# A change to a kernel

A Trainium2 kernel in raw Bass. Each change is traced through the code before it is run; then its result is given, and at the end why.

## The inputs

The reference program's inputs, by name, type and shape:

~~~text
L0_attn_x: float32 [8, 1024, 128]
L0_attn_W_disp: float32 [128, 256]
L0_attn_W_val: float32 [128, 128]
L0_attn_rel_pos_emb: float32 [64, 16]
L0_attn_W_strain: float32 [16, 16]
L0_attn_W_pos: float32 [16, 16]
L0_attn_W_bond: float32 [16, 1]
L0_attn_W_dmg: float32 [16, 16]
L0_attn_b_dmg: float32 [16]
L0_attn_W_dmg_out: float32 [16, 1]
L0_attn_b_dmg_out: float32 [1]
L0_attn_W_cproj: float32 [128, 128]
L0_ffn_router_w: float32 [160, 128]
L0_ffn_expert_bias: float32 [160]
L0_ffn_w_gate: float32 [160, 64, 128]
L0_ffn_w_down: float32 [160, 128, 64]
L0_ffn_w_gate_shared: float32 [64, 128]
L0_ffn_w_down_shared: float32 [128, 64]
~~~

## The kernel

This version passes the check below. Parts that the changes do not touch are left out, as marked.

~~~python
from collections import namedtuple
from contextlib import ExitStack
import concourse.bass as bass
from concourse import mybir
F32 = mybir.dt.float32
BF16 = mybir.dt.bfloat16
I32 = mybir.dt.int32
U32 = mybir.dt.uint32
ALU = mybir.AluOpType
ACT = mybir.ActivationFunctionType
AX = mybir.AxisListType
P = 128
NEG = -1.0e30
LN_EPS = 1e-5
GATE_EPS = 1e-9
ROUTED_SCALE = 2.5
FAR = -1.0e9
TOPK = 8
POOL_ITEMS = (3,)
Programs = namedtuple("Programs", "sync gpsimd scalar vector tensor")
BIASED = (6, 14)
def moe_attention_layer(nc, x, w_dispT, w_val, relT, w_strain, w_pos, w_bond, w_dmg, b_dmg,
                        w_dmg_out, b_dmg_out, w_cproj, router_wT, expert_bias, w_expert,
                        w_gate_sharedT, w_down_sharedT, out):
    B, T, C = x.shape
    D, E = relT.shape[1], relT.shape[0]
    H = w_dispT.shape[0] // E
    HS = C // H
    NE = router_wT.shape[1]
    I = w_gate_sharedT.shape[1]
    HG = 2
    HH = H // HG
    TC = 512
    CB = T // TC
    NCH = B * CB
    J = TC // P
    NBLK = NCH * J
    NTOK = B * T
    PAD = D
    SW = TC + PAD
    NTILE = NTOK * TOPK // P + NE
    NSLOT = NTILE * P
    TB = 4
    NBATCH = NTILE // TB
    ZR = NSLOT // NCH // P
    BUF = 8
    BANDW = P * HH
    HALF = P // 2
    assert C == P and HH * E == P and D == HALF and NTILE % (BUF * TB) == 0
    with ExitStack() as ctx:
        def dram(name, shape, dt=F32):
            return nc.dram_tensor(name, shape, dt).ap()
        def sem(name):
            return ctx.enter_context(nc.semaphore(name))
# ... lines 55 to 65 left out
        def chunk_rows(t, it):
            return t[bass.ds(it * TC, TC), :].rearrange("(j p) c -> p j c", p=P)
        held = sem("held")
        def some(n):
            return not isinstance(n, int) or n > 0
        def peeled(e, n, body):
            body(0)
            with e.Fori(1, n) as i:
                body(i)
        def ahead(e, n, body):
            body(0)
            with e.Fori(1, n - 1) as i:
                body(i)
            body(n - 1, last=True)
        def sb(name, shape, dt=F32, c=ctx):
            return c.enter_context(nc.sbuf_tensor(name, shape, dt))
        ident = sb("ident", [P, P])
        gates_all = sb("gates_all", [P, NBLK * TOPK])
        slots_all = sb("slots_all", [P, NBLK * TOPK])
# ... lines 85 to 106 left out
        with ExitStack() as c:
# ... lines 108 to 116 left out
            psw = c.enter_context(nc.psum_tensor("psw", [P, 5, 512], F32))
# ... lines 118 to 124 left out
            with nc.Block() as block:
# ... lines 126 to 147 left out
                def _(pool):
# ... lines 149 to 153 left out
                    pool.affine_select(out=bm[:], in_=bm[:], compare_op=ALU.is_ge, fill=0.0, base=E - 1,
                                       pattern=[[E, HH]], channel_multiplier=-1).then_inc(blockmask_ready, 1)
                    pool.memset(ident[:], 0.0).then_inc(pool_step, 1)
                    pool.memset(mask_sb[:], 0.0).then_inc(pool_step, 1)
                    pool.memset(tri[:], 1.0)
# ... lines 159 to 161 left out
                    pool.affine_select(out=mask_sb[:], in_=mask_sb[:], compare_op=ALU.is_ge, fill=NEG,
                                       base=-(D - 1), pattern=[[1, D]], channel_multiplier=1).then_inc(pool_step, 1)
                    pool.affine_select(out=ident[:], in_=ident[:], compare_op=ALU.not_equal, fill=1.0, base=0,
                                       pattern=[[-1, P]], channel_multiplier=1)
                    pool.affine_select(out=tri[:], in_=tri[:], compare_op=ALU.is_gt, fill=0.0, base=0,
# ... lines 167 to 193 left out
                def _(pe):
                    pe.wait_ge(loaded, 16 * 15)
                    for ty in range(2):
                        pe.wait_ge(bd_ready, ty + 1)
                        for g in range(HG):
                            pe.matmul(psw[:, ty * HG + g, 0:P], wdT[:, g, :], bd[:, ty, :], start=True, stop=True)
                    pe.matmul(psw[:, 4, 0:D], wpos_sb[:], rel_sb[:], start=True, stop=True).then_inc(w1_done, 1)
        with ExitStack() as c:
# ... lines 202 to 224 left out
            ps_t = c.enter_context(nc.psum_tensor("ps_t", [P, TC], F32))
            ps_s = c.enter_context(nc.psum_tensor("ps_s", [P, 2, TC], F32))
            ps_v = c.enter_context(nc.psum_tensor("ps_v", [P, J, C], F32))
            ps_r = c.enter_context(nc.psum_tensor("ps_r", [P, 2, 512], F32))
            ps_h = c.enter_context(nc.psum_tensor("ps_h", [P, TC], F32))
            ps_y = c.enter_context(nc.psum_tensor("ps_y", [P, J, C], F32))
# ... lines 231 to 243 left out
            STEPS = 3 * J + 10
            def rank_ps(j):
                return ps_r[:, j // 2, (j % 2) * NE:(j % 2 + 1) * NE]
            with nc.Block() as block:
                @block.sync
                def _(sp):
                    def load(it, u):
                        sp.dma_start(xin[:, u], chunk_rows(x_rows, it)).then_inc(x_loaded[u], 16)
# ... lines 252 to 276 left out
                    def root(it):
                        pool.wait_ge(var_ready, it + 1)
                        pool.tensor_tensor(rstd[:], ve[:], mhalf[:], ALU.pow).then_inc(rstd_ready, 1)
# ... lines 280 to 302 left out
                    def copy_turned(it):
                        act.wait_ge(xt_done, it + 1)
                        act.activation(xT[:], ps_t[:], ACT.Copy).then_inc(xt_copied, 1)
# ... lines 306 to 325 left out
                def _(pe):
                    def turn(it):
                        if some(it):
                            pe.wait_ge(xt_copied, it)
                        for j in range(J):
                            pe.wait_ge(xn_ready, J * it + j + 1)
                            t = pe.transpose(ps_t[:, j * P:(j + 1) * P], xn[:, j, :], ident[:])
                        t.then_inc(xt_done, 1)
                    def body(it, last=False):
# ... lines 335 to 373 left out
                    def stats(it, loads, u):
                        if some(16 * loads):
                            dve.wait_ge(x_loaded[u], 16 * loads)
                        for j in range(J):
                            dve.bn_stats(st6[:, j, :], xin[:, u, j, :]).then_inc(stats_ready, 1)
                        dve.wait_ge(stats_ready, 2 * J * it + J)
                        dve.sem_inc(held, 1)
                        for j in range(J):
                            dve.bn_aggr(mv[:, j, :], st6[:, j, :]).then_inc(stats_ready, 1)
                        dve.wait_ge(stats_ready, 2 * J * it + 2 * J)
                        dve.tensor_scalar(ve[:], mv[:, :, 1], LN_EPS, None, ALU.add).then_inc(var_ready, 1)
                    def norm(it, u):
                        dve.wait_ge(rstd_ready, it + 1)
                        if some(16 * it):
                            dve.wait_ge(stored["xn"], 16 * it)
                        if some(it):
                            dve.wait_ge(xt_done, it)
                        for j in range(J):
                            dve.tensor_scalar(xn[:, j, :], xin[:, u, j, :], mv[:, j, 0:1], rstd[:, j:j + 1],
                                              ALU.subtract, ALU.mult).then_inc(xn_ready, 1)
# ... lines 394 to 482 left out
                    def then(ins):
                        nonlocal n
                        n += 1
                        ins.then_inc(place_step, 1)
                        if some(n):
                            dve.wait_ge(place_step, n)
# ... lines 489 to 507 left out
                def _(sp):
                    sp.wait_ge(tiles_known, 1)
                    sp.dma_start(tile_expert_dram.rearrange("o (g p) -> p (o g)", p=P), tei[:], allow_slow_non_contiguous=True)\
                        .then_inc(te_stored, 16)
        NS = J * TOPK
        with ExitStack() as c:
            slot_moved, slot_sorted = sem("slot_moved"), sem("slot_sorted")
            with nc.Block() as block:
                @block.sync
                def _(sp):
                    sp.wait_ge(te_stored, 16)
                @block.vector
                def _(dve):
                    def move(it):
                        ranks = ranks_all[:, it * J:(it + 1) * J, :]
                        dve.tensor_tensor(ranks, ranks, carry[:].unsqueeze(1).to_broadcast([P, J, NE]), ALU.add)\
                            .then_inc(slot_moved, 1)
                    move(0)
                    for it in range(NCH):
                        if it + 1 < NCH:
                            move(it + 1)
                        dve.wait_ge(slot_moved, it + 1)
                        for j in range(it * J, (it + 1) * J):
                            last = dve.max(slots_all[:, j * TOPK:(j + 1) * TOPK], ranks_all[:, j, :])
                        last.then_inc(slot_sorted, 1)
                    dve.wait_ge(slot_sorted, NCH)
        routing.close()
        start.close()
        NI = 16
        CH = 4
        NSTEP = 2 * NCH
        win_loaded = [sem(f"win_loaded{g}") for g in range(HG)]
        sub_dve, sub_pool, gelu_done, item_done = sem("sub_dve"), sem("sub_pool"), sem("gelu_done"), sem("item_done")
        tanh_done, logits_in = sem("tanh_done"), sem("logits_in")
        turned, tokens_in, max_in, exped = sem("turned"), sem("tokens_in"), sem("max_in"), sem("exped")
        o_scale, o_scaled, o_turned = sem("o_scale"), sem("o_scaled"), sem("o_turned")
        band_out, band_in, band_turned, band_copied = sem("band_out"), sem("band_in"), sem("band_turned"), sem("band_copied")
        av_done, v_loaded, v_spread = sem("av_done"), sem("v_loaded"), sem("v_spread")
        mask_loaded, part_loaded = sem("mask_loaded"), sem("part_loaded")
        o_copied, cproj_done, y_copied = sem("o_copied"), sem("cproj_done"), sem("y_copied")
        y_ready, y_stored = sem("y_ready"), sem("y_stored")
        v_zeroed = sem("v_zeroed")
        here_done = sem("here_done")
        rows_in, slots_here = sem("rows_in"), sem("slots_here")
        scattered = [sem(f"scattered{u}") for u in range(2)]
        gates_here, base_in = sem("gates_here"), sem("base_in")
        gathered = [sem(f"gathered{j}") for j in range(J)]
        weighed, routed_summed, acc_added = sem("weighed"), sem("routed_summed"), sem("acc_added")
        routed_stored = sem("routed_stored")
        te_in = sem("te_in")
        rows_loaded = [sem(f"rows_loaded{u}") for u in range(BUF)]
        experts_loaded = [sem(f"experts_loaded{u}") for u in range(BUF)]
        experts_loaded_pool = [sem(f"experts_loaded_pool{u}") for u in range(BUF)]
        ys_stored = [sem(f"ys_stored{u}") for u in range(BUF)]
        rows_turned, rows_copied, up_done = sem("rows_turned"), sem("rows_copied"), sem("up_done")
        gate_done, hidden_done, down_done = sem("gate_done"), sem("hidden_done"), sem("down_done")
        ys_ready = sem("ys_ready")
        u_dve = sb("u_dve", [P, 4, 8, TC])
        u_pool = sb("u_pool", [P, 2, 8, TC])
        s_win = sb("s_win", [P, HG, 2, SW])
        tanh_sb = sb("tanh_sb", [P, 2, TC])
        lg = sb("lg", [P, 2, CH, TC])
        ml = sb("ml", [P, J, D, HH])
        mx = sb("mx", [P, J, HH])
        oinv = sb("oinv", [P, J, HH])
        o_sb = sb("o_sb", [P, J, C])
        band = sb("band", [P, J, BANDW])
        at_sb = sb("at_sb", [P, 2, 4, P])
        v_raw = sb("v_raw", [P, 2 * J, C])
        v_one = sb("v_one", [P, 2 * J, H, HS + 1])
        mask_t = sb("mask_t", [P, D])
        oT_sb = sb("oT_sb", [P, TC])
        part_t = sb("part_t", [P, J, C])
        y_sb = sb("y_sb", [P, J, C])
        slot_now = sb("slot_now", [P, 2, NS], U32)
        xr = sb("xr", [P, 2, J, C])
        yg = sb("yg", [P, NS, C])
        gate_now = sb("gate_now", [P, 2, NS])
        acc = sb("acc", [P, 2, J, C])
        te_sb = sb("te_sb", [1, 6 * P], I32)
        self_gelu = sb("self_gelu", [P, 2])
        self_ready = sem("self_ready")
        ps_4 = ctx.enter_context(nc.psum_tensor("ps_4", [P, 4, TC], F32))
        ps_here = ctx.enter_context(nc.psum_tensor("ps_here", [P, 2, TC], F32))
        ps_2 = ctx.enter_context(nc.psum_tensor("ps_2", [P, 2, TC], F32))
        ps_l, ps_d = ps_4[:, 0:2], ps_4[:, 2]
        ps_acc = ps_4[:, 3].rearrange("p (j c) -> p j c", j=J)
        ps_u = ps_2[:, 0]
        ps_o = ps_2[:, 1, 0:J * HH * (HS + 1)].rearrange("p (j h e) -> p j h e", j=J, h=HH)
        def attention(half):
            first, end = half * NSTEP // 2, (half + 1) * NSTEP // 2
            it0 = first // 2
            biased = ((), BIASED)[half]
            chunk0 = (1 - half) * NCH // 2 - it0
            on_pool = POOL_ITEMS
            NP = len(on_pool)
            dve_of = [sum(q % 4 not in on_pool for q in range(n + 1)) for n in range(NI)]
            pool_of = [n + 1 - dve_of[n] for n in range(NI)]
            ND, NPI = dve_of[-1], pool_of[-1]
            def steps(e, step):
                for s, st in enumerate((("i", "ies", "iesa", "iesat"), ("isa", "iesaty", "iesat", "iesaty"))[half], first):
                    step(s, s // 2, s % 2, st)
                with e.Fori(it0 + 2, it0 + NCH // 2 - 1) as it:
                    for par in range(2):
                        step(it * 2 + par, it, par, ("iesat", "iesaty")[par])
                for s, st in enumerate((("iesat", "iesaty", "et"), ("iesat", "iesaty", "esat", "aty", "t", "y"))[half],
                                       end - 2):
                    step(s, s // 2, s % 2, st)
            def offsets(n):
                return n // 4, 16 * (n // 4) + 8 * (n % 4 // 2), n % 2
            def distances(n):
                return 7 if n >= 14 else 8
            def windows(par, ty, d0, nd):
                row = s_win[:, par, ty, d0 + 1:d0 + 1 + TC]
                return bass.AP(row.tensor, row.offset, [list(row.ap[0]), [1, nd], [1, TC]])
            def item_buffer(n):
                if n % 4 in on_pool:
                    return u_pool[:, (pool_of[n] - 1) % 2]
                return u_dve[:, (dve_of[n] - 1) % 4]
            def buffer_free(n):
                if n % 4 in on_pool:
                    return n + 1 - 8 // NP
                return max(m for m in range(-NI, n) if m % 4 not in on_pool
                           and (m // NI * ND + dve_of[m % NI]) == dve_of[n] - 4) + 1
            def sync(sp):
                def load_windows(b, tc, it, par):
                    if some(it):
                        if some(ND * (2 * it + par - 1)):
                            sp.wait_ge(sub_dve, ND * (2 * it + par - 1))
                            sp.sem_inc(held, 1)
                        if some(NPI * (2 * it + par - 1)):
                            sp.wait_ge(sub_pool, NPI * (2 * it + par - 1))
                            sp.sem_inc(held, 1)
                    for ty in range(2):
                        sp.dma_start(s_win[:, par, ty, :],
                                     s_dram[ty * HG + par, bass.ds(b, 1), :, bass.ds(tc * TC, SW)]
                                     .rearrange("b p t -> p (b t)")).then_inc(win_loaded[par], 16)
                def load_chunk(b, tc, it):
                    if some(4 * it):
                        sp.wait_ge(turned, 8 * it)
                    sp.dma_start(mask_t[:], mask_dram[bass.ds(tc, 1)].rearrange("n p d -> p (n d)"))\
                        .then_inc(mask_loaded, 16)
                    if some(it):
                        sp.wait_ge(v_spread, it)
                    for w in range(2 * J):
                        sp.dma_start(v_raw[:, w, :],
                                     val_dram[bass.ds(b, 1), bass.ds(tc * TC + w * HALF + 1, P), :]
                                     .rearrange("b p c -> p (b c)")).then_inc(v_loaded, 16)
                def band_trip(u):
                    sp.wait_ge(exped, u + 1)
                    sp.sem_inc(held, 1)
                    if some(16 * u):
                        sp.wait_ge(band_in, 16 * u)
                        sp.sem_inc(held, 1)
                    for h in range(2):
                        first = band_dram[0, :, h * HALF:(h + 1) * HALF, :]
                        skewed = bass.AP(first.tensor, first.offset,
                                         [[BANDW + HH, HALF], [P * BANDW, J], [1, D * HH]])
                        sp.dma_start(skewed, ml[h * HALF:(h + 1) * HALF].rearrange("p j d h -> p j (d h)"))\
                            .then_inc(band_out, 16)
                    sp.wait_ge(band_out, 32 * u + 32)
                    sp.sem_inc(held, 1)
# ... lines 670 to 672 left out
                def late(it):
                    return it >= NCH // 2 if isinstance(it, int) else half == 1
                def rows_of(it):
                    if late(it):
                        return chunk_rows(out_rows, it - NCH // 2)
                    return chunk_rows(part_dram, it + NCH // 2)
                def load_part(it):
                    if some(16 * it):
                        sp.wait_ge(y_stored, 16 * it)
                        sp.sem_inc(held, 1)
                    if late(it):
                        if some(16 * (it - it0 + 1)):
                            sp.wait_ge(routed_stored, 16 * (it - it0 + 1))
                            sp.sem_inc(held, 1)
                    sp.dma_start(part_t[:], rows_of(it))\
                        .then_inc(part_loaded, 16)
                def store_y(it):
                    sp.wait_ge(y_ready, it + 1)
                    sp.sem_inc(held, 1)
                    sp.dma_start(rows_of(it), y_sb[:]).then_inc(y_stored, 16)
                def load_rows(it, par):
                    s = 2 * it + par
                    if some(16 * NS * it):
                        sp.wait_ge(scattered[par], 16 * NS * it)
                        sp.sem_inc(held, 1)
                    if some(16 * s):
                        sp.wait_ge(rows_in, 16 * s)
                        sp.sem_inc(held, 1)
                    sp.dma_start(xr[:, par], chunk_rows(xn_dram, s)).then_inc(rows_in, 16)
                def store_routed(t, par):
                    if some(2 * (t - 1)):
                        sp.wait_ge(acc_added, 2 * (t - 1))
                        sp.sem_inc(held, 1)
                    if some(16 * (t - 2)):
                        sp.wait_ge(routed_stored, 16 * (t - 2))
                        sp.sem_inc(held, 1)
                    sp.dma_start(chunk_rows(out_rows, t - 2), acc[:, par]).then_inc(routed_stored, 16)
                def load_base(t, par):
                    if some(16 * (t - 2) if some(t - 2) else 0):
                        sp.wait_ge(routed_stored, 16 * (t - 2) if some(t - 2) else 0)
                        sp.sem_inc(held, 1)
                    if some(16 * (t - 1)):
                        sp.wait_ge(base_in, 16 * (t - 1))
                        sp.sem_inc(held, 1)
                    sp.dma_start(acc[:, 1 - par], chunk_rows(part_dram, t - 1)).then_inc(base_in, 16)
                def routed(it, par):
                    if half == 0:
                        if not late(it):
                            load_rows(it, par)
                        return
                    t = 2 * it + par - first
                    if some(t - 1):
                        store_routed(t, par)
                    if some(t):
                        load_base(t, par)
# ... lines 728 to 748 left out
                if half == 0:
                    chunk(0, 0, NCH // 2, rest=False)
                    for u in range(2):
                        sp.wait_ge(scattered[u], 16 * NS * (NCH // 2))
                    return
                store_routed(NCH, 0)
                load_base(NCH, 0)
                band_trip(end - 2)
                band_trip(end - 1)
                store_routed(NCH + 1, 1)
                sp.wait_ge(routed_stored, 16 * NCH)
                for it in (NCH - 2, NCH - 1):
                    load_part(it)
                    store_y(it)
                sp.wait_ge(y_stored, 16 * NCH)
            def gpsimd(pool):
                if half == 0:
                    pool.memset(v_one[:], 1.0).then_inc(v_zeroed, 1)
                    pool.wait_ge(v_zeroed, 1)
                def spread(it):
                    pool.wait_ge(v_loaded, 16 * 2 * J * (it + 1))
                    if some(16 * it):
                        pool.wait_ge(av_done, 16 * it)
                        pool.sem_inc(held, 1)
                    pool.tensor_copy(v_one[:, :, :, 0:HS], v_raw[:].rearrange("p w (h e) -> p w h e", h=H))\
                        .then_inc(v_spread, 1)
                def route(s, par, j):
                    pool.wait_ge(slots_here, s + 1)
                    pool.sem_inc(held, 1)
                    if half == 0:
                        pool.wait_ge(rows_in, 16 * (s + 1))
                        pool.sem_inc(held, 1)
                        for i in range(j * TOPK, (j + 1) * TOPK):
                            pool.indirect_dma_start(
                                xslot_dram, bass.IndirectOffsetOnAxis(ap=slot_now[:, par, i:i + 1], axis=0),
                                xr[:, par, j, :], None).then_inc(scattered[par], 16)
                    else:
                        if some(s - first):
                            pool.wait_ge(routed_summed, 2 * (s - first - 1) + j // 2 + 1)
                            pool.sem_inc(held, 1)
                        for i in range(j * TOPK, (j + 1) * TOPK):
                            pool.indirect_dma_start(
                                yg[:, i, :], None, yslot_dram,
                                bass.IndirectOffsetOnAxis(ap=slot_now[:, par, i:i + 1], axis=0)).then_inc(gathered[j], 16)
                def step(s, it, par, st):
                    for n in range(NI):
                        cgrp, d0, ty = offsets(n)
                        if "i" in st and n % 4 in on_pool:
                            if pool_of[n] == 1:
                                pool.wait_ge(win_loaded[par], 32 * it + 32)
                            if some(NI * s + buffer_free(n)):
                                pool.wait_ge(item_done, NI * s + buffer_free(n))
                            pool.tensor_tensor(
                                item_buffer(n)[:, 0:distances(n)], windows(par, ty, d0, distances(n)),
                                s_win[:, par, ty, PAD:PAD + TC].unsqueeze(1).to_broadcast([P, distances(n), TC]),
                                ALU.subtract).then_inc(sub_pool, 1)
                        if "y" in st and n == 12:
                            if some(it - 1):
                                pool.wait_ge(y_copied, it - 1)
                            if some(16 * (it - 1)):
                                pool.wait_ge(part_loaded, 16 * (it - 1))
                            pool.tensor_tensor(y_sb[:], y_sb[:], part_t[:], ALU.add).then_inc(y_ready, 1)
                        if "i" in st and n % 4 == 3:
                            route(s, par, n // 4)
                        if "a" in st and n == 7 and par == 0:
                            spread(it - 1)
                steps(pool, step)
            def scalar(act):
                def bring(s, it, par):
                    if half == 0:
                        if some(16 * NS * it):
                            act.wait_ge(scattered[par], 16 * NS * it)
                            act.sem_inc(held, 1)
                    else:
                        if some(2 * (s - first - 1)):
                            act.wait_ge(weighed, 2 * (s - first - 1))
                            act.sem_inc(held, 1)
                    act.activation(slot_now[:, par], slots_all[:, bass.ds((s - first) * NS, NS)], ACT.Copy)\
                        .then_inc(slots_here, 1)
                def gates(s, par):
                    if some(2 * (s - first - 1)):
                        act.wait_ge(weighed, 2 * (s - first - 1))
                    act.activation(gate_now[:, par], gates_all[:, bass.ds((s - first) * NS, NS)], ACT.Copy)\
                        .then_inc(gates_here, 1)
                def step(s, it, par, st):
                    for n in range(NI):
                        cgrp, d0, ty = offsets(n)
                        if "i" in st and n == 0 and isinstance(s, int) and s == first:
                            bring(s, it, par)
                        if half == 1 and "i" in st and n == 6:
                            gates(s, par)
                        if n % 4 == 1 and ("i" in st if n > 1 else "e" in st):
                            k = 4 * s + cgrp - 1
                            act.wait_ge(item_done, 4 * k + 4)
                            if some(k - 1):
                                act.wait_ge(logits_in, k - 1)
                            act.activation(tanh_sb[:, (cgrp - 1) % 2], ps_d[:], ACT.Tanh,
                                           bias=hbout[:], scale=0.5).then_inc(tanh_done, 1)
                        if "i" in st:
                            if n % 4 in on_pool:
                                if some(NPI * s + pool_of[n]):
                                    act.wait_ge(sub_pool, NPI * s + pool_of[n])
                            else:
                                if some(ND * s + dve_of[n]):
                                    act.wait_ge(sub_dve, ND * s + dve_of[n])
                            u = item_buffer(n)[:, 0:distances(n)]
                            if n in biased:
                                for d in range(distances(n)):
                                    last = act.activation(u[:, d, :], u[:, d, :], ACT.Gelu,
                                                          bias=rpos[:, d0 + d:d0 + d + 1])
                                last.then_inc(gelu_done, 1)
                            elif ty:
                                act.activation(u, u, ACT.Gelu, bias=bdmg_sb[:]).then_inc(gelu_done, 1)
                            else:
                                act.activation(u, u, ACT.Gelu).then_inc(gelu_done, 1)
                        if n == 9 and "i" in st and (not isinstance(s, int) or s + 1 < end):
                            bring(s + 1, it + par, 1 - par)
                        if "s" in st and n == 12:
                            act.wait_ge(tokens_in, 4 * s)
                            act.activation(ml[:], ml[:], ACT.Exp).then_inc(exped, 1)
                        for k, u in ((n - 9, s - 2) if n >= 9 and "a" in st else (0, None),
                                     (7, s - 3) if n == 0 and "t" in st else (0, None)):
                            if u is not None:
                                act.wait_ge(band_turned, 8 * u + k + 1)
                                if some(8 * u + k - 1):
                                    act.wait_ge(av_done, 8 * u + k - 1)
                                act.activation(at_sb[:, k % 2].rearrange("p i t -> p (i t)"), ps_u[:], ACT.Copy)\
                                    .then_inc(band_copied, 1)
                        if "y" in st and n == 2:
                            act.wait_ge(o_turned, it - 1)
                            act.activation(oT_sb[:], ps_u[:], ACT.Copy).then_inc(o_copied, 1)
                        if "y" in st and n == 4:
                            if some(it - 1):
                                act.wait_ge(cproj_done, it - 1)
                            if some(16 * (it - 2)):
                                act.wait_ge(y_stored, 16 * (it - 2))
                            act.activation(y_sb[:].rearrange("p j c -> p (j c)"), ps_u[:], ACT.Copy)\
                                .then_inc(y_copied, 1)
                if half == 0:
                    act.activation(self_gelu[:, 0:1], rpos[:, D - 1:D], ACT.Gelu)
                    act.activation(self_gelu[:, 1:2], bdmg_sb[:], ACT.Gelu).then_inc(self_ready, 1)
                steps(act, step)
            def vector(dve):
                def weigh(t, old, pair):
                    if pair == 0:
                        dve.wait_ge(gates_here, t)
                    for j in (2 * pair, 2 * pair + 1):
                        dve.wait_ge(gathered[j], 16 * TOPK * t)
                    rows = slice(2 * pair * TOPK, (2 * pair + 2) * TOPK)
                    dve.tensor_tensor(yg[:, rows, :], yg[:, rows, :],
                                      gate_now[:, old, rows].unsqueeze(2).to_broadcast([P, 2 * TOPK, C]),
                                      ALU.mult).then_inc(weighed, 1)
                def add_base(t, old, pair):
                    dve.wait_ge(routed_summed, 2 * (t - 1) + pair + 1)
                    if pair == 0:
                        dve.wait_ge(base_in, 16 * t)
                    dve.tensor_tensor(acc[:, old, 2 * pair:2 * pair + 2, :], ps_acc[:, 2 * pair:2 * pair + 2, :],
                                      acc[:, old, 2 * pair:2 * pair + 2, :], ALU.add).then_inc(acc_added, 1)
                def step(s, it, par, st):
                    for n in range(NI):
                        cgrp, d0, ty = offsets(n)
                        if half == 1 and "s" in st and n == 3 and some(s - first):
                            add_base(s - first, 1 - par, 0)
                            weigh(s - first, 1 - par, 1)
                        if "i" in st and n % 4 not in on_pool:
                            if dve_of[n] == 1:
                                dve.wait_ge(win_loaded[par], 32 * it + 32)
                                dve.wait_ge(here_done, s + 1)
                            if some(NI * s + buffer_free(n)):
                                dve.wait_ge(item_done, NI * s + buffer_free(n))
                            here = ps_here[:, ty, :]
                            if ty or n in biased:
                                last = dve.tensor_tensor(item_buffer(n)[:, 0:distances(n)],
                                                         windows(par, ty, d0, distances(n)),
                                                         here.unsqueeze(1).to_broadcast([P, distances(n), TC]),
                                                         ALU.subtract)
                            else:
                                for d in range(distances(n)):
                                    last = dve.scalar_tensor_tensor(
                                        out=item_buffer(n)[:, d, :], in0=s_win[:, par, ty, d0 + d + 1:d0 + d + 1 + TC],
                                        scalar=rpos[:, d0 + d:d0 + d + 1], in1=here, op0=ALU.add, op1=ALU.subtract)
                            last.then_inc(sub_dve, 1)
                        if n % 4 == 0 and ("i" in st if n > 4 else "e" in st):
                            k = 4 * s + cgrp - 2
                            dve.wait_ge(tanh_done, k + 1)
                            if n > 4:
                                if some(4 * (s - 1)):
                                    dve.wait_ge(turned, 4 * (s - 1))
                            dve.scalar_tensor_tensor(out=lg[:, par if n > 4 else 1 - par, (cgrp - 2) % 4, :],
                                                     in0=tanh_sb[:, (cgrp - 2) % 2], scalar=-5.0,
                                                     in1=ps_l[:, (cgrp - 2) % 2], op0=ALU.mult,
                                                     op1=ALU.add).then_inc(logits_in, 1)
                        if "s" in st and 8 <= n <= 11:
                            j = n - 8
                            dve.wait_ge(turned, 4 * (s - 1) + j + 1)
                            logit = ps_u[:].rearrange("p (d h) -> p d h", h=HH)
                            dve.tensor_reduce(mx[:, j, :], logit.rearrange("p d h -> p h d"), AX.X, ALU.max)\
                                .then_inc(max_in, 1)
                            if j == 0 and some(32 * (s - 1)):
                                dve.wait_ge(band_out, 32 * (s - 1))
                            dve.wait_ge(max_in, 4 * (s - 1) + j + 1)
                            dve.tensor_tensor(ml[:, j], logit, mx[:, j, :].unsqueeze(1).to_broadcast([P, D, HH]),
                                              ALU.subtract).then_inc(tokens_in, 1)
                        if half == 1 and "s" in st and n == 11 and some(s - first):
                            add_base(s - first, 1 - par, 1)
                        if half == 1 and "i" in st and n == 11:
                            weigh(s - first + 1, par, 0)
                        if "t" in st and n == 6:
                            dve.wait_ge(av_done, 8 * (s - 2))
                            dve.reciprocal(oinv[:], ps_o[:, :, :, HS]).then_inc(o_scale, 1)
                            if par == 1 and some(it - 1 if "y" in st else 0):
                                dve.wait_ge(o_turned, it - 1 if "y" in st else 0)
                            dve.wait_ge(o_scale, s - 2)
                            dve.tensor_tensor(
                                o_sb[:, :, (1 - par) * HALF:(2 - par) * HALF].rearrange("p j (h e) -> p j h e", h=HH),
                                ps_o[:, :, :, 0:HS], oinv[:].unsqueeze(3).to_broadcast([P, J, HH, HS]),
                                ALU.mult).then_inc(o_scaled, 1)
                if half == 1:
                    dve.wait_ge(down_done, NBATCH)
                    for u in range(BUF):
                        dve.wait_ge(ys_stored[u], 16 * (NBATCH // BUF))
                steps(dve, step)
            def tensor(pe):
                def values(u, k, itu, h0):
                    j = k // 2
                    if k == 0:
                        pe.wait_ge(v_spread, itu + 1)
                        if some(u):
                            pe.wait_ge(o_scaled, u)
                    pe.wait_ge(band_copied, 8 * u + k + 1)
                    for i in range(4):
                        h = 4 * (k % 2) + i
                        for half in range(2):
                            tokens = slice(half * HALF, (half + 1) * HALF)
                            last = pe.matmul(ps_o[tokens, j, h, :], at_sb[:, k % 2, i, tokens],
                                             v_one[:, 2 * j + half, h0 + h, :], start=True, stop=True)
                    last.then_inc(av_done, 1)
                def here(s, it, par):
                    if some(ND * s):
                        pe.wait_ge(sub_dve, ND * s)
                    pe.wait_ge(win_loaded[par], 32 * it + 32)
                    for ty in range(2):
                        last = pe.matmul(ps_here[:, ty, :], ident[:], s_win[:, par, ty, PAD:PAD + TC],
                                         start=True, stop=True)
                    last.then_inc(here_done, 1)
                def sum_routed(t, pair):
                    pe.wait_ge(weighed, 2 * (t - 1) + pair + 1)
                    if some(2 * (t - 1) + pair - 1):
                        pe.wait_ge(acc_added, 2 * (t - 1) + pair - 1)
                    picked = yg[:].rearrange("p (j k) c -> p j k c", j=J)
                    for k in range(TOPK):
                        last = pe.matmul(ps_acc[:, 2 * pair:2 * pair + 2, :], ident[:],
                                         picked[:, 2 * pair:2 * pair + 2, k, :],
                                         start=(k == 0), stop=(k == TOPK - 1))
                    last.then_inc(routed_summed, 1)
                def step(s, it, par, st):
                    more = "i" in st and (not isinstance(s, int) or s + 1 < end)
                    for n in range(NI):
                        cgrp, d0, ty = offsets(n)
                        if "i" in st:
                            if n % 4 == 0:
                                if some(4 * s + cgrp - 1):
                                    pe.wait_ge(logits_in, 4 * s + cgrp - 1)
                            if n % 4 == 1:
                                if some(4 * s + cgrp):
                                    pe.wait_ge(tanh_done, 4 * s + cgrp)
                            pe.wait_ge(gelu_done, NI * s + n + 1)
                            for d in range(8):
                                q, g = (d0 + d) % 16 // 4, d % 4
                                logit = ps_d if ty else ps_l[:, cgrp % 2]
                                terms = item_buffer(n)[:, d, :] if d < distances(n) else \
                                    self_gelu[:, ty:ty + 1].to_broadcast([P, TC])
                                last = pe.matmul(logit[32 * g:32 * g + 32, :], wsel[:, ty, q, :], terms,
                                                 start=(q == 0), stop=(q == 3))
                            last.then_inc(item_done, 1)
                        if half == 1 and "s" in st and n == 2 and some(s - first):
                            sum_routed(s - first, 1)
                        if half == 1 and "i" in st and n == 11:
                            sum_routed(s - first + 1, 0)
                        if more and n == 12:
                            here(s + 1, it + par, 1 - par)
                        if "t" in st and n < 2:
                            values(s - 3, 6 + n, it - 1 if par else it - 2, HH - HH * par)
                        if "y" in st and n == 1:
                            if some(s - 3):
                                pe.wait_ge(o_scaled, s - 3)
                            if some(8 * (s - 2) if "t" in st or "a" in st else 8 * (s - 3)):
                                pe.wait_ge(band_copied, 8 * (s - 2) if "t" in st or "a" in st else 8 * (s - 3))
                            for j in range(J):
                                last = pe.transpose(ps_u[:, j * P:(j + 1) * P], o_sb[:, j, :], ident[:])
                            last.then_inc(o_turned, 1)
                        if "y" in st and n == 3:
                            if some(it - 1):
                                pe.wait_ge(o_copied, it - 1)
                            for j in range(J):
                                last = pe.matmul(ps_u[:, j * P:(j + 1) * P], oT_sb[:, j * P:(j + 1) * P], wc_sb[:],
                                                 start=True, stop=True)
                            last.then_inc(cproj_done, 1)
                        if "s" in st and 4 <= n <= 7:
                            j = n - 4
                            if j == 0:
                                if some(4 * s):
                                    pe.wait_ge(logits_in, 4 * s)
                                if "y" in st:
                                    pe.wait_ge(y_copied, it - 1)
                                if "t" in st:
                                    if some(8 * (s - 2)):
                                        pe.wait_ge(band_copied, 8 * (s - 2))
                            if some(4 * (s - 1) + j):
                                pe.wait_ge(tokens_in, 4 * (s - 1) + j)
                            if j == 0:
                                pe.wait_ge(mask_loaded, 16 * ((it if par else it - 1) + 1))
                                pe.matmul(ps_u[:].rearrange("p (d h) -> p d h", h=HH), ident[:],
                                          mask_t[:].unsqueeze(2).to_broadcast([P, D, HH]), start=True, stop=False)
                            for g in range(CH):
                                tokens = lg[:, 1 - par, g, j * P:(j + 1) * P]
                                logit = ps_u[:, P * g:P * g + P].rearrange("p (q g h) -> p g q h", g=4, h=HH)
                                if j == 0:
                                    last = pe.matmul(logit, tokens, ident[:], start=False, stop=(g == CH - 1))
                                else:
                                    last = pe.transpose(logit, tokens, ident[:])
                            last.then_inc(turned, 1)
                        if "a" in st and n >= 8:
                            k = n - 8
# ... lines 1073 to 1081 left out
                            for i in range(4):
                                last = pe.transpose(ps_u[:, i * P:(i + 1) * P],
                                                    band[:, k // 2, 4 * (k % 2) + i:BANDW:HH], ident[:])
                            last.then_inc(band_turned, 1)
                            if k >= 2:
                                values(s - 2, k - 2, it - 1, HH * par)
                if half == 1:
                    pe.wait_ge(ys_ready, NBATCH)
                here(first, it0, 0)
                if half == 0:
                    pe.wait_ge(self_ready, 1)
                steps(pe, step)
            return Programs(sync, gpsimd, scalar, vector, tensor)
        def experts():
            xs, we, ys = (u_dve[:, b].rearrange("p b (i c) -> p b i c", c=C) for b in range(3))
            xsT, sg, hs = (u_pool[:, 0, 2 * b:2 * b + 2, :] for b in range(3))
            ps_x, ps_e = ps_here, ps_2
            ps_z = ps_4[:].rearrange("p (u h) f -> p u h f", u=2)
            def slot_rows(t, n):
                return t[bass.ds(n * TB * P, TB * P), :].rearrange("(i p) c -> p i c", p=P)
            def batches(e, stages):
                def step(k, u):
                    for lag, stage in stages:
                        kk, uu = (k, u - lag) if u >= lag else (k - 1, u - lag + BUF)
                        if some(kk + 1) and some(NBATCH // BUF - kk if isinstance(kk, int) else 1):
                            stage(BUF * kk + uu, kk, uu)
# ... lines 1108 to 1114 left out
            def load_experts(e, loaded_by, n, k, u, tiles):
                if some(n - (BUF - 1)):
                    e.wait_ge(down_done, n - (BUF - 1))
                    e.sem_inc(held, 1)
                for i in tiles:
                    row = e.value_load(te_sb[0:1, bass.ds(n * TB + i, 1)], min_val=0, max_val=NE - 1)
                    e.dma_start(we[:, u, i, :], w_expert[bass.ds(row, 1)].rearrange("e p f -> p (e f)"))\
                        .then_inc(loaded_by[u], 16)
            def sync(sp):
                sp.dma_start(te_sb[:], tile_expert_dram).then_inc(te_in, 16)
                sp.wait_ge(te_in, 16)
                sp.wait_ge(item_done, NI * NSTEP // 2)
                def load(n, k, u):
                    if some(n - (BUF - 1)):
                        sp.wait_ge(rows_turned, n - (BUF - 1))
                    sp.dma_start(xs[:, u], slot_rows(xslot_dram, n)).then_inc(rows_loaded[u], 16)
                    load_experts(sp, experts_loaded, n, k, u, (0, 1))
                batches(sp, [(0, load)])
            def tensor(pe):
                def turn(n, k, u):
                    pe.wait_ge(rows_loaded[u], 16 * k + 16)
                    if some(n - 1):
                        pe.wait_ge(rows_copied, n - 1)
                    for i in range(TB):
                        last = pe.transpose(ps_x[:, u % 2, i * P:(i + 1) * P], xs[:, u, i, :], ident[:])
                    last.then_inc(rows_turned, 1)
                def up(n, k, u):
                    pe.wait_ge(experts_loaded[u], 16 * (TB - 1) * (k + 1))
                    pe.wait_ge(experts_loaded_pool[u], 16 * (k + 1))
                    pe.wait_ge(rows_copied, n + 1)
                    if some(n - 1):
                        pe.wait_ge(hidden_done, n - 1)
                    for i in range(TB):
                        for half in range(2):
                            last = pe.matmul(ps_e[half * I:(half + 1) * I, u % 2, i * P:(i + 1) * P],
                                             we[:, u, i, 0:I], xsT[:, u % 2, i * P:(i + 1) * P],
                                             start=True, stop=True)
                    last.then_inc(up_done, 1)
                def down(n, k, u):
                    pe.wait_ge(hidden_done, n + 1)
                    if some(n - 1):
                        pe.wait_ge(ys_ready, n - 1)
                    for i in range(TB):
                        for half in range(2):
                            rows = slice(half * I, (half + 1) * I)
                            last = pe.matmul(ps_z[:, u % 2, half, i * I:(i + 1) * I],
                                             hs[rows, u % 2, i * P:(i + 1) * P], we[rows, u, i, I:2 * I],
                                             start=True, stop=True)
                    last.then_inc(down_done, 1)
# ... lines 1164 to 1172 left out
                def copy_rows(n, k, u):
                    act.wait_ge(rows_turned, n + 1)
                    if some(n - 1):
                        act.wait_ge(up_done, n - 1)
                    act.activation(xsT[:, u % 2], ps_x[:, u % 2], ACT.Copy).then_inc(rows_copied, 1)
                def gate(n, k, u):
                    act.wait_ge(up_done, n + 1)
                    if some(n - 1):
                        act.wait_ge(hidden_done, n - 1)
                    act.activation(sg[:, u % 2], ps_e[:, u % 2], ACT.Sigmoid).then_inc(gate_done, 1)
                def load(n, k, u):
                    load_experts(act, experts_loaded, n, k, u, (2,))
# ... lines 1185 to 1188 left out
                def hidden(n, k, u):
                    dve.wait_ge(gate_done, n + 1)
                    if some(n - 1):
                        dve.wait_ge(down_done, n - 1)
                    dve.tensor_tensor(hs[:, u % 2], sg[:, u % 2], ps_e[:, u % 2], ALU.mult).then_inc(hidden_done, 1)
                def copy_out(n, k, u):
                    dve.wait_ge(down_done, n + 1)
                    if some(16 * k):
                        dve.wait_ge(ys_stored[u], 16 * k)
                    dve.tensor_copy(ys[:, u].rearrange("p i (h c) -> p h i c", h=2),
                                    ps_z[:, u % 2, :, 0:TB * I].rearrange("p h (i c) -> p h i c", i=TB))\
                        .then_inc(ys_ready, 1)
                batches(dve, [(0, hidden), (1, copy_out)])
            def gpsimd(pool):
                def store(n, k, u):
                    pool.wait_ge(ys_ready, n + 1)
                    pool.dma_start(slot_rows(yslot_dram, n), ys[:, u]).then_inc(ys_stored[u], 16)
                def load(n, k, u):
                    load_experts(pool, experts_loaded_pool, n, k, u, (3,))
                pool.wait_ge(te_in, 16)
                pool.wait_ge(item_done, NI * NSTEP // 2)
                batches(pool, [(0, load), (6, store)])
                for u in range(BUF):
                    pool.wait_ge(ys_stored[u], 16 * (NBATCH // BUF))
# ... lines 1213 to 1216 left out
            def _(sp):
                first_half.sync(sp)
                expert_phase.sync(sp)
                second_half.sync(sp)
            @block.gpsimd
            def _(pool):
                first_half.gpsimd(pool)
                expert_phase.gpsimd(pool)
                second_half.gpsimd(pool)
            @block.scalar
            def _(act):
                first_half.scalar(act)
                expert_phase.scalar(act)
                second_half.scalar(act)
            @block.vector
            def _(dve):
                first_half.vector(dve)
                expert_phase.vector(dve)
                second_half.vector(dve)
            @block.tensor
            def _(pe):
                first_half.tensor(pe)
                expert_phase.tensor(pe)
                second_half.tensor(pe)
_OUT = ((8, 1024, 128), "float32")
def kernel(**inputs):
# ... lines 1243 to 1250 left out
    half = wd.shape[2] // 2
    wd = _np.concatenate([wd[:, :, :half], wd[:, :, half:]], axis=1)
    laid = {
# ... lines 1254 to 1257 left out
        "w_strain": _np.tile(a["attn_W_strain"], (heads, 1)),
        "w_pos": _np.tile(a["attn_W_pos"], (1, heads)),
        "w_bond": _np.tile(a["attn_W_bond"], (heads, 1)),
        "w_dmg": _np.tile(a["attn_W_dmg"], (heads, 1)),
        "b_dmg": _np.tile(a["attn_b_dmg"][:, None], (heads, 1)),
        "w_dmg_out": _np.tile(a["attn_W_dmg_out"], (heads, 1)),
        "b_dmg_out": _np.tile(a["attn_b_dmg_out"][:, None], (128, 1)),
# ... lines 1265 to 1273 left out
    for name, v in laid.items():
        arrays[f"in_{name}"] = _np.ascontiguousarray(v)
        args.append(nc.dram_tensor(f"in_{name}", v.shape, _mybir.dt.from_np(v.dtype), kind="ExternalInput").ap())
    args.append(nc.dram_tensor("out_0", _OUT[0], _mybir.dt.from_np(_np.dtype(_OUT[1])), kind="ExternalOutput").ap())
# ... lines 1278 to 1281 left out
~~~

## The check

Each version is built for the chip and then run in the instruction-level simulator with its race detector on. The run must end, and the outputs must be finite and agree with the reference within bounds. A version can fail by a data race, a semaphore race, a deadlock, NaN or inf, wrong values, a read of memory that it has not written, or a refusal by the build. The simulator fills memory that was never written with NaN and refuses most reads of bytes that still belong to an earlier tile.

## Change 1, to the kernel above

~~~diff
--- before.py
+++ after.py
@@ -582,7 +582,6 @@
         slot_now = sb("slot_now", [P, 2, NS], U32)
         xr = sb("xr", [P, 2, J, C])
         yg = sb("yg", [P, NS, C])
-        gate_now = sb("gate_now", [P, 2, NS])
         acc = sb("acc", [P, 2, J, C])
         te_sb = sb("te_sb", [1, 6 * P], I32)
         self_gelu = sb("self_gelu", [P, 2])
@@ -594,6 +593,7 @@
         ps_acc = ps_4[:, 3].rearrange("p (j c) -> p j c", j=J)
         ps_u = ps_2[:, 0]
         ps_o = ps_2[:, 1, 0:J * HH * (HS + 1)].rearrange("p (j h e) -> p j h e", j=J, h=HH)
+        gate_now = ps_2[:, 1, TC - 2 * NS:TC].rearrange("p (u k) -> p u k", u=2)
         def attention(half):
             first, end = half * NSTEP // 2, (half + 1) * NSTEP // 2
             it0 = first // 2
~~~

### Trace

1. The diff, hunk by hunk.
 - Hunk 1 removes the SBUF tensor `gate_now` of shape [P, 2, NS], fp32.
 - Hunk 2 makes `gate_now` a view of `ps_2[:, 1, TC - 2 * NS:TC]`. This is PSUM, the same 2 KiB bank as `ps_o`. Its writer is `gates` and its reader is `weigh`; the semaphores concerned are `gates_here`, `weighed`, `o_scaled`, `av_done`.

2. Shapes. J = 4 and TOPK = 8, so NS = 32 and the view covers columns 448..511. `values` uses `h = 4 * (k % 2) + i`, so HH = 8, H = 16 and HS = 8. `ps_o` therefore takes 4*8*9 = 288 columns, 0..287. Do the bytes overlap? No, the columns are disjoint. The remaining question is the bank.

3. Operand rules. `gates` is an ACT Copy with an fp32 output to PSUM, which is a 4-byte write. `weigh` reads `yg` from SBUF and `gate_now` from PSUM, so it has one PSUM tensor input. GpSimd touches neither. Both uses are legal.

4. First write before first read. `weigh(t, old, 0)` waits `gates_here, t`. At s = first, `gates` runs at ACT n = 6 into `par` 0, and `weigh(1, 0, 0)` at DVE n = 11 waits for 1. The slots match. The matmuls of `ps_o` use `start=True`, which clears written-bits over the bank but leaves the data, so the gate values remain.

5. Expert phase. `ps_e = ps_2` covers this bank too. The second half's PE starts after `pe.wait_ge(ys_ready, NBATCH)`, and ACT at n = 5 waits `item_done` of this half before `gates`. That reuse is ordered.

6. Bank sharing. The Trainium skill's PSUM page says two different engines on one bank and quadrant at once collide, even at disjoint columns, and that reads against reads count. All accesses here span all four quadrants, or a half of the partitions that shares quadrants with the others. Each pair of engines needs an order.

7. ACT `gates` against PE `values`. In step s, `values(s - 3, 6)` and `(s - 3, 7)` run at PE n = 0 and 1. ACT at n = 5 waits `item_done` 4*(4s)+4 = 16s+4, which PE posts at n = 3, after both. The later `values` at PE n >= 10 follow `gelu_done` 16s+11, posted by an ACT instruction behind `gates`. This pair closes.

8. DVE `weigh` against PE `values`. In a middle step s of the second half with "a", PE at n = 10 runs `values(s - 2, 0, ...)`. It waits on `v_spread`, `o_scaled >= s - 2` and `band_copied`. DVE at n = 11 runs `weigh(s - first + 1, par, 0)`, which waits on `gates_here` and `gathered[0..1]`. Does anything order the two? PE's `sum_routed` waits for `weighed`, but it sits at n = 11, behind the n = 10 matmuls. DVE's waits up to n = 11 are `item_done` for an item four DVE buffers back, `tanh_done`, `turned`, and `routed_summed` from PE n = 2. None covers PE n = 10. For DVE n = 10, dve_of = 9 and the buffer held item 5, giving `item_done` 16s+6. The read of bank 1 by DVE and its write by PE are unordered.

9. The other pair of `weigh`, at DVE n = 3. It runs in step s next to `values(s - 3, 6)` and `(s - 3, 7)` at PE n = 0 and 1. DVE has passed `item_done` only for earlier items: at n = 2, buffer_free gives the item after n = -4's, namely 16s-3. `gates_here` and `gathered` say nothing of PE n = 0 and 1 of step s. This pair is unordered as well.

10. ACT `gates` against DVE reads of `ps_o`. DVE at n = 6 with "t" issues `reciprocal` and the `o_sb` multiply after item 6. ACT issues `gates` before gelu 6, so it needs no `sub_dve` for item 6. Its own wait, `weighed >= 2*(s - first - 1)`, belongs to the previous step. In the other direction DVE waits `av_done` 8*(s-2), not `gates_here`. ACT write and DVE read of one bank are unordered.

11. Was the bank safe before? `ps_o` was written by PE after `o_scaled` and read by DVE after `av_done` 8*(s-2), so its two users alternated. The new accesses stand outside that handshake.

12. Weighing. No space, dtype or deadlock fault appears: no wait was added or removed. The gate values themselves are placed correctly. Three unordered cross-engine pairs on one bank remain; the pair in step 8 arises in the second half's first steps. The left-out lines of `tensor` at n >= 8 could hold a wait for the band, but step 10 does not depend on them. The forecast is a PSUM bank conflict reported as a data race.

Verdict before the run: it fails with a data race (chance of passing: 6 in 100).

### Result

The version failed with a data race.

~~~text
PsumBankConflict: PSUM bank conflict (core 0): PE WRITE(ps_2) and the earlier DVE READ(ps_2) both use PSUM bank 7, partitions 0-31, and nothing orders them: the earlier instruction is DVE instruction #2504 and engine PE is only synchronized with DVE instructions through #2503.
Prior Instruction I-8691 : DVE TensorTensor wait:S[gathered1]>=128 out=[dt.float32@yg_set:[[4096, 128], [1, 2048]]] in=[dt.float32@yg_set:[[4096, 128], [1, 2048]], dt.float32@ps_2_set+960:[[1024, 128], [1, 16], [0, 128]]] op=AluOpType.mult  update:S[weighed]++1
Current Instruction I-12631 :  PE Matmult wait:S[band_copied]>=113 out=[dt.float32@ps_2_set+512:[[1024, 64], [1, 9]]] in=[dt.float32@v_one_set:[[1152, 128], [1, 9]], dt.float32@at_sb_set:[[1024, 128], [1, 64]]] start_tensor_calc=True stop_tensor_calc=True tile_size=(128, 64) tile_position=(0, 0) 
~~~

## Trying a fix

Steps 8 to 10 found this fault. `band_copied>=113` is `values` with u = 14, k = 0, at s = first = 16; `gathered1>=128` is `weigh` with t = 1, pair 0, and `ps_2_set+960` is column 448 of the `ps_o` bank. All three engine pairs need an order.

~~~diff
--- before.py
+++ after.py
@@ -827,4 +827,5 @@
                         .then_inc(slots_here, 1)
                 def gates(s, par):
+                    act.wait_ge(o_scaled, s - 2)
                     if some(2 * (s - first - 1)):
                         act.wait_ge(weighed, 2 * (s - first - 1))
@@ -895,4 +896,5 @@
                     for j in (2 * pair, 2 * pair + 1):
                         dve.wait_ge(gathered[j], 16 * TOPK * t)
+                    dve.wait_ge(av_done, 8 * (first + t - 3) + (8 if pair else 1))
                     rows = slice(2 * pair * TOPK, (2 * pair + 2) * TOPK)
                     dve.tensor_tensor(yg[:, rows, :], yg[:, rows, :],
~~~

Pair 0 now follows the PE matmuls of n = 10, pair 1 those of n = 0 and 1; PE's next `values` stands behind `sum_routed`, which waits for `weighed`. `gates` follows the DVE reads of n = 6, and `weigh` already waits for `gates_here`. The risk is a deadlock: PE n = 10 needs `v_spread` and the band, whose loads sit partly in left-out lines. The printed waits show no cycle, so a pass is likely. Chance of passing: 84 in 100.

The patched version passed the check.

The pass confirms that the added order ends the bank conflicts in the simulator, without a deadlock; the patched version was not run on a chip. The patch cures the fault: the waits order the real accesses, and `gate_now` stays in PSUM. It gives up `weigh` overlapping `values`, and `gates` overlapping the DVE reads of `ps_o`. "All three engine pairs" is false: steps 8 and 9 both concern DVE and PE, step 10 ACT and DVE. No run tested either wait alone.

## Why change 1 failed

The deciding rule is from the Trainium skill's PSUM page and the message: two engines on one bank and quadrant need an order, even at disjoint columns. Before the change `gate_now` lay in SBUF, so `weigh` and `gates` never touched this bank, and `o_scaled` and `av_done` ordered its users within the attention code.

A chip would be harmed when the accesses overlap: the page measures a `PSUM_COLLISION` error, with wrong data for colliding reads.

The trace in hindsight. The verdict before the run was right. Step 8 decided it and names the reported pair. Step 9 is false in "the item after n = -4's, namely 16s-3". `dve_of[2]` is 3, so the sought count is -1. With ND = 12 that means `dve_of` = 11, item 13, m = -3, and `buffer_free(2)` = -2, giving 16s-2. The step's finding stands, since PE n = 0 and 1 come later still. Step 8's list of DVE waits is incomplete: among others it omits `here_done` and, in a step with "t", `av_done` 8*(s-2) at DVE n = 6. PE posts both before its n = 10, so that finding stands too.

Step 8 rested partly on left-out PE lines at n >= 8; the message shows that no ordering wait stands there. The pairs of steps 9 and 10 were not reported by a run; the code of the failing version leaves both unordered. The patched version orders them, by `av_done` in `weigh` and `o_scaled` in `gates`.

To carry over. When a buffer moves from SBUF into spare columns of a PSUM bank, list every engine that touches that bank. For each two accesses by different engines that share a quadrant, check that waits, directly or through other engines, order the one before the other, however disjoint the columns are. Check this also between one round's accesses and the next round's.
